# A change to a kernel

A Trainium2 kernel in Tile for eight cores. Each change is traced through the code before it is run; then its result is given, and at the end why.

## The inputs

From the reference program:

~~~python
kernel_name = 'mk_seq_preln_d1_jaxref_r8_2adf8d'
~~~

The reference program's inputs, by name, type and shape, before any split over the cores:

~~~text
L0_attn_x: bfloat16 [32, 256, 128]
L0_attn_w_in: bfloat16 [384, 128]
L0_attn_b_in: bfloat16 [384]
L0_attn_w_out: bfloat16 [128, 128]
L0_attn_b_out: bfloat16 [128]
L0_ffn_gate_w: bfloat16 [16, 128]
L0_ffn_e_bias: bfloat16 [16]
L0_ffn_gate_proj: bfloat16 [16, 64, 128]
L0_ffn_up_proj: bfloat16 [16, 64, 128]
L0_ffn_down_proj: bfloat16 [16, 128, 64]
L0_ffn_shared_gate_w: bfloat16 [64, 128]
L0_ffn_shared_up_w: bfloat16 [64, 128]
L0_ffn_shared_down_w: bfloat16 [128, 64]
~~~

## The kernel

This version passes the check below.

~~~python
import numpy as np
import ml_dtypes
import concourse.bass as bass
import concourse.tile as tile
from concourse import mybir
from concourse.libnrt import PhysicalAddress, logical_to_physical_core_id
from concourse.kernels.custom_comms.operand import get_peer_info
ACT = mybir.ActivationFunctionType
ALU = mybir.AluOpType
AX = mybir.AxisListType
BF = mybir.dt.bfloat16
F32 = mybir.dt.float32
NEG = -30000.0
SCALE = 1.0 / np.sqrt(8.0)
WIN = {
    0: (0, 0, 0, 160),
    1: (0, 160, 32, 160),
    2: (0, 320, 64, 160),
    3: (1, 0, 96, 160),
    4: (1, 160, 128, 128),
    7: (1, 288, 224, 32),
    5: (1, 320, 160, 96),
    6: (1, 416, 192, 64),
}
def input_shard_spec():
    return {"L0_attn_x": (("core_a", "core_b", "hbm"), None, None)}
def _consts():
    r = np.arange(128)
    ident = np.eye(128, dtype=np.float32)
    dlt = (r[:, None] % 32 == r[None, :] % 32).astype(np.float32)
    j = np.arange(32)
    diag = np.where((r[:, None] % 32) > j[None, :], NEG, 0.0)
    tail = np.where((r[:, None] % 32) < j[None, :], NEG, 0.0)
    mb = np.concatenate([diag, tail] * 4 + [diag] * 4, axis=1)
    onesb = (r[:, None] // 32 == np.arange(32)[None, :] // 8).astype(np.float32)
    cb = np.concatenate([ident, dlt, mb, onesb], axis=1).astype(ml_dtypes.bfloat16)
    hm = ((r[:, None] // 8) % 4 == np.arange(4)[None, :]).astype(np.float32)
    pm = (r[:, None] // 32 == np.arange(4)[None, :]).astype(np.float32)
    cf = np.concatenate([hm, pm], axis=1).astype(np.float32)
    return cb, cf
def kernel(tc, ins, outs):
    nc = tc.nc
    out = outs[0]
    x = ins["L0_attn_x"]
    w_in, b_in = ins["L0_attn_w_in"], ins["L0_attn_b_in"]
    w_out, b_out = ins["L0_attn_w_out"], ins["L0_attn_b_out"]
    gate_w, e_bias = ins["L0_ffn_gate_w"], ins["L0_ffn_e_bias"]
    gate_proj, up_proj, down_proj = ins["L0_ffn_gate_proj"], ins["L0_ffn_up_proj"], ins["L0_ffn_down_proj"]
    sgw, suw, sdw = ins["L0_ffn_shared_gate_w"], ins["L0_ffn_shared_up_w"], ins["L0_ffn_shared_down_w"]
    cb_np, cf_np = _consts()
    cb_d = nc.inline_tensor(cb_np, name="kconst_b")
    cf_d = nc.inline_tensor(cf_np, name="kconst_f")
    hd = np.arange(128) // 8
    sblk_d = nc.inline_tensor((hd[:, None] == hd[None, :]).astype(ml_dtypes.bfloat16), name="kconst_s")
    qi, ki = np.arange(256)[:, None], np.arange(256)[None, :]
    allow_d = nc.inline_tensor(((ki <= qi) & (ki >= qi - 128)).astype(ml_dtypes.bfloat16), name="kconst_a")
    wt_d = nc.dram_tensor("wt_scratch", [32, 512], BF)
    FLIM = 1.66
    V, G, S, T = nc.vector, nc.gpsimd, nc.scalar, nc.tensor
    ET = mybir.EngineType
    from contextlib import ExitStack
    with ExitStack() as es:
        cp = es.enter_context(tc.sbuf_pool(name="cp", bufs=1))
        wk = es.enter_context(tc.sbuf_pool(name="wk", bufs=3))
        pp = es.enter_context(tc.sbuf_pool(name="pp", bufs=9))
        hp = es.enter_context(tc.sbuf_pool(name="hp", bufs=2))
        up_ = es.enter_context(tc.sbuf_pool(name="up", bufs=8))
        h2p = es.enter_context(tc.sbuf_pool(name="h2p", bufs=8))
        ps_pv = es.enter_context(tc.psum_pool(name="ps_pv", bufs=1))
        ps_mm = es.enter_context(tc.psum_pool(name="ps_mm", bufs=3))
        es_sc = ExitStack()
        ps_sc = es_sc.enter_context(tc.psum_pool(name="ps_sc", bufs=2))
        def sb(shape, dt, name):
            return cp.tile(shape, dt, name=name)
        epst = sb([128, 1], F32, "epst")
        V.memset(epst[:], 1e-5)
        mhalf = sb([128, 2], F32, "mhalf")
        V.memset(mhalf[:], -0.5)
        tiny = sb([128, 1], F32, "tiny")
        V.memset(tiny[:], 1e-30)
        every = [sb([128, 8, 512 if n == 0 else 256], BF, f"every{n}") for n in range(3)]
        zz = sb([128, 512], BF, "zz")
        V.memset(zz[:], 0.0)
        def spin(n, cols=512, pool=None):
            t = (pool or ps_mm).tile([128, 512], F32, name="f" if pool else "mm")
            for _ in range(n):
                T.matmul(t[:, 0:cols], zz[:, 0:128], zz[:, 0:cols], start=True, stop=True)
        S.preload_act_table_set("natural_log_exp_and_others")
        xb = [sb([128, 2, 128], BF, f"xb{b}") for b in range(4)]
        xd = x.rearrange("b (p s) e -> b p s e", s=2)
        cb = sb([128, 672], BF, "cb")
        wi = sb([128, 3, 128], BF, "wi")
        nc.sync.dma_start(out=xb[0][:], in_=xd[0])
        nc.sync.dma_start(out=cb[:, 0:128], in_=cb_d[:, 0:128])
        nc.sync.dma_start(out=wi[:], in_=w_in.rearrange("(j p) h -> p j h", p=128))
        S.dma_start(out=cb[:, 128:672], in_=cb_d[:, 128:672])
        nc.sync.dma_start(out=xb[1][:], in_=xd[1])
        bi = sb([128, 3], BF, "bi")
        with nc.allow_non_contiguous_dma(reason="bias columns"):
            G.dma_start(out=bi[:], in_=b_in.rearrange("(j p) -> p j", p=128))
        bqr = sb([1, 128], BF, "bqr")
        G.dma_start(out=bqr[:], in_=b_in[None, 0:128])
        cf = sb([128, 8], F32, "cf")
        G.dma_start(out=cf[:], in_=cf_d[:, :])
        for b in (2, 3):
            nc.sync.dma_start(out=xb[b][:], in_=xd[b])
        wo = sb([128, 128], BF, "wo")
        nc.sync.dma_start(out=wo[:], in_=w_out[:, :])
        bob = sb([128, 128], BF, "bob")
        nc.sync.dma_start(out=bob[:], in_=b_out[None, :].to_broadcast([128, 128]))
        gp = sb([128, 8, 128], BF, "gp")
        nc.sync.dma_start(out=gp[:], in_=gate_proj.rearrange("(j e) i h -> (e i) j h", e=2))
        up = sb([128, 8, 128], BF, "up")
        nc.sync.dma_start(out=up[:], in_=up_proj.rearrange("(j e) i h -> (e i) j h", e=2))
        gw = sb([16, 128], BF, "gw")
        nc.sync.dma_start(out=gw[:], in_=gate_w[:, :])
        dp = sb([128, 16, 64], BF, "dp")
        with nc.allow_non_contiguous_dma(reason="128 byte runs"):
            nc.sync.dma_start(out=dp[:], in_=down_proj.rearrange("e h i -> h e i"))
        ebb = sb([128, 16], BF, "ebb")
        nc.sync.dma_start(out=ebb[:], in_=e_bias[None, :].to_broadcast([128, 16]))
        sgu = sb([128, 128], BF, "sgu")
        nc.sync.dma_start(out=sgu[0:64, :], in_=sgw[:, :])
        nc.sync.dma_start(out=sgu[64:128, :], in_=suw[:, :])
        sblk = sb([128, 128], BF, "sblk")
        nc.sync.dma_start(out=sblk[:], in_=sblk_d[:, :])
        sd = sb([128, 2, 64], BF, "sd")
        nc.sync.dma_start(out=sd[:, 0, :], in_=sdw[:, :])
        nc.sync.dma_start(out=sd[:, 1, :], in_=sdw[:, :])
        ident = cb[:, 0:128]
        dlt = cb[:, 128:256]
        mb = cb[:, 256:640]
        onesb = cb[:, 640:672]
        hm = cf[:, 0:4]
        pm = cf[:, 4:8]
        bif = sb([128, 3], F32, "bif")
        G.tensor_copy(bif[:], bi[:])
        identf = sb([128, 128], F32, "identf")
        G.tensor_copy(identf[:], ident)
        wiT = sb([128, 3, 128], BF, "wiT")
        woT = sb([128, 128], BF, "woT")
        gT = sb([128, 8, 128], BF, "gT")
        uT = sb([128, 8, 128], BF, "uT")
        dT = sb([128, 10, 128], BF, "dT")
        sT = sb([128, 4, 128], BF, "sT")
        gwT = sb([128, 16], F32, "gwT")
        G.memset(sT[:], 0.0)
        G.memset(dT[:, 8:10, :], 0.0)
        ebf = sb([128, 16], F32, "ebf")
        ebf2 = sb([128, 16], F32, "ebf2")
        gsb = [sb([128, 4, 10], F32, f"gsb{h}") for h in range(2)]
        tmb = [sb([128, 4, 20], F32, f"tmb{h}") for h in range(2)]
        for h in range(2):
            G.memset(gsb[h][:, :, 4:10], 3.0e38)
            G.memset(tmb[h][:, :, 16:20], 3.0e38)
        def tr4(srcs, dst, eng):
            n = len(srcs)
            pt = ps_mm.tile([128, 4, 128], BF, name="mm")
            for k, s_ in enumerate(srcs):
                T.transpose(pt[:, k, :], s_, ident)
            if eng == "a":
                S.copy(dst, pt[:, 0:n, :])
            else:
                V.tensor_copy(dst, pt[:, 0:n, :])
        def stats(src, n):
            st = wk.tile([128, n, 6], F32, name="st")
            mv = wk.tile([128, n, 2], F32, name="mv")
            for k in range(n):
                V.bn_stats(st[:, k, :], src[:, k, :])
            for k in range(n):
                V.bn_aggr(mv[:, k, :], st[:, k, :])
            return mv
        xn, xnT, QT, KB, VB = {}, {}, {}, {}, {}
        def ln1(bs):
            n = 2 * len(bs)
            mv = wk.tile([128, n, 2], F32, name=f"mv1{n}")
            st = wk.tile([128, n, 6], F32, name=f"st1{n}")
            for k in range(n):
                V.bn_stats(st[:, k, :], xb[bs[k // 2]][:, k % 2, :])
            for k in range(n):
                V.bn_aggr(mv[:, k, :], st[:, k, :])
            lnv = wk.tile([128, n, 1], F32, name=f"lnv1{n}")
            rst = wk.tile([128, n, 1], F32, name=f"rst1{n}")
            S.activation(lnv[:], mv[:, :, 1:2], ACT.Ln, bias=epst[:, 0:1])
            S.activation(rst[:], lnv[:], ACT.Exp, scale=-0.5)
            for m, b in enumerate(bs):
                t = sb([128, 2, 128], BF, f"xn{b}")
                for k in range(2):
                    i = 2 * m + k
                    (V if b == 0 else G).tensor_scalar(t[:, k, :], xb[b][:, k, :], mv[:, i, 0:1], rst[:, i, :],
                                                       ALU.subtract, ALU.mult)
                xn[b] = t
        def xT(b):
            pt = ps_mm.tile([128, 2, 128], BF, name="mm")
            for k in range(2):
                T.transpose(pt[:, k, :], xn[b][:, k, :], ident)
            t = sb([128, 256], BF, f"xnT{b}")
            V.tensor_copy(t[:].rearrange("e (p s) -> e s p", s=2), pt[:])
            xnT[b] = t
        def qk(b):
            t = xnT[b]
            k_ps = ps_mm.tile([128, 256], F32, name="mm")
            T.matmul(k_ps[:], wiT[:, 1, :], t[:], start=True, stop=True)
            q_ps = ps_mm.tile([128, 256], F32, name="mm")
            T.matmul(q_ps[:], wiT[:, 0, :], t[:], start=True, stop=True)
            kt = sb([128, 256], BF, f"KT{b}")
            S.copy(kt[:], k_ps[:])
            q = sb([128, 256], BF, f"QT{b}")
            S.activation(q[:], q_ps[:], ACT.Identity, bias=bif[:, 0:1])
            QT[b] = q
            kb = sb([128, 8, 4, 32], BF, f"KB{b}")
            for g in range(4):
                V.tensor_scalar(kb[:, :, g, :], kt[:].rearrange("p (k c) -> p k c", c=32), hm[:, g:g + 1], None, ALU.mult)
            KB[b] = kb
        def vst(b):
            v_ps = ps_mm.tile([128, 8, 32], F32, name="mm")
            wv4 = wiT[:, 2, :].rearrange("e (q g d) -> e g q d", g=4, d=8)
            for kk in range(8):
                for g in range(4):
                    T.matmul(v_ps[32 * g:32 * g + 32, kk, :], xnT[b][:, 32 * kk:32 * kk + 32], wv4[:, g],
                             start=True, stop=True, tile_position=(0, 32 * g), skip_group_check=True)
            vc = sb([128, 8, 32], BF, f"vc{b}")
            V.tensor_copy(vc[:], v_ps[:])
            vb = sb([128, 8, 4, 4, 8], BF, f"VB{b}")
            for g in range(4):
                (G if g % 2 else V).tensor_scalar(
                    vb[:, :, :, g, :], vc[:].rearrange("p k (q d) -> p k q d", d=8), pm[:, g:g + 1], None, ALU.mult)
            VB[b] = vb
        P = {}
        def scores(b, pair, half):
            sc = ps_sc.tile([128, 2, 512], F32, name="sc")
            first = True
            for kk in ((0, 1, 2) if half == 0 else (3, 4, 5, 6, 7)):
                _, off, q0, w = WIN[kk]
                for n in range(2):
                    i = 2 * pair + n
                    rs = slice(32 * i, 32 * i + 32)
                    T.matmul(sc[:, n, off:off + w], KB[b][rs, kk].rearrange("p g c -> p (g c)"),
                             QT[b][rs, q0:q0 + w], start=first, stop=False,
                             tile_position=(32 * i, 0), skip_group_check=True)
                first = False
            for part in range(1 if half == 0 else 2):
                for n in range(2):
                    i = 2 * pair + n
                    rs = slice(32 * i, 32 * i + 32)
                    if half == 0:
                        blk = sc[:, n, 0:480].rearrange("p (k t j) -> p k t j", t=5, j=32)[:, :, 0::4, :]
                        m = mb[rs, 0:192]
                    elif part == 0:
                        blk = sc[:, n, 0:320].rearrange("p (k t j) -> p k t j", t=5, j=32)[:, :, 0::4, :]
                        m = mb[rs, 192:320]
                    else:
                        blk = sc[:, n, 320:512].rearrange("p (k t j) -> p k t j", t=3, j=32)[:, :, 0, :]
                        m = mb[rs, 320:384]
                    T.matmul(blk, dlt[rs, :], m, start=False, stop=(half == 0 or part == 1),
                             tile_position=(32 * i, 0), skip_group_check=True)
            p = pp.tile([128, 2, 480], BF, name="P")
            S.activation(p[:], sc[:, :, 0:480], ACT.Exp, scale=float(SCALE))
            P[b, pair, half] = p
        at = {}
        pvt = {}
        def pvst(b):
            pv = ps_pv.tile([128, 2, 256], F32, name="pv")
            for c in range(2):
                for n, kk in enumerate((0, 5, 1, 2, 3, 4, 6, 7)):
                    _, off, q0, w = WIN[kk]
                    for i in range(4):
                        rs = slice(32 * i, 32 * i + 32)
                        lhs = onesb if c else VB[b][:, kk, i].rearrange("p g d -> p (g d)")
                        T.matmul(pv[rs, c, q0:q0 + w], lhs, P[b, i // 2, 0 if kk < 3 else 1][:, i % 2, off:off + w],
                                 start=(n == 0 and c == 0), stop=(n == 7 and c == 1),
                                 tile_position=(0, 32 * i), skip_group_check=True)
            pvt[b] = pv
        rect = {}
        def rec_act(b):
            rec = wk.tile([128, 256], F32, name="rec")
            S.activation(rec[:], pvt[b][:, 1, :], ACT.Ln)
            S.activation(rec[:], rec[:], ACT.Exp, scale=-1.0)
            rect[b] = rec
        def at_dve(b):
            a = wk.tile([128, 256], BF, name="at")
            V.tensor_mul(a[:], pvt[b][:, 0, :], rect[b][:])
            at[b] = a
        def recst(b):
            rec_act(b)
            at_dve(b)
        x2h = [sb([128, 4, 128], F32, f"x2{h}") for h in range(2)]
        x2 = [x2h[b // 2][:, 2 * (b % 2):2 * (b % 2) + 2, :] for b in range(4)]
        xr = [sb([128, 2, 128], F32, f"xr{b}") for b in range(4)]
        xf = {}
        opt = {}
        def o_mm(b):
            o_ps = ps_mm.tile([128, 2, 128], F32, name="mm")
            av = at[b][:].rearrange("e (p s) -> e s p", s=2)
            for s_ in range(2):
                T.matmul(o_ps[:, s_, :], av[:, s_, :], woT[:], start=(s_ == 0), stop=(s_ == 1), skip_group_check=True)
            opt[b] = o_ps
        def x2_dve(b, fill=None):
            V.tensor_add(x2[b], opt[b][:], xr[b][:])
            if fill:
                fill()
            st = wk.tile([128, 2, 6], F32, name="st")
            mv = wk.tile([128, 2, 2], F32, name="mv")
            for k in range(2):
                V.bn_stats(st[:, k, :], x2[b][:, k, :])
            if fill:
                fill()
            for k in range(2):
                V.bn_aggr(mv[:, k, :], st[:, k, :])
            lnv = wk.tile([128, 2, 1], F32, name="lnv")
            rst = wk.tile([128, 2, 1], F32, name="rst")
            G.tensor_scalar(lnv[:], mv[:, :, 1:2], 1e-5, None, ALU.add)
            G.tensor_tensor(rst[:], lnv[:], mhalf[:].unsqueeze(2), ALU.pow)
            lnq[b] = (mv, rst)
        def oproj(b):
            o_mm(b)
            x2_dve(b)
        lnq = {}
        def lnap(b):
            mv, rst = lnq[b]
            f = wk.tile([128, 2, 128], F32, name="xf")
            for k in range(2):
                V.tensor_scalar(f[:, k, :], x2[b][:, k, :], mv[:, k, 0:1], rst[:, k, :],
                                                         ALU.subtract, ALU.mult)
            xf[b] = f
        xhT = [sb([128, 512], BF, f"xhT{h}") for h in range(2)]
        loT = {}
        sc_t = [sb([128, 4, 16], F32, f"s{h}") for h in range(2)]
        def ln2T_pe(b):
            h, o = b // 2, (b % 2) * 256
            pt = ps_mm.tile([128, 2, 128], F32, name="mm")
            for k in range(2):
                T.transpose(pt[:, k, :], xf[b][:, k, :], identf[:])
            t = wk.tile([128, 256], F32, name="xf32")
            S.copy(t[:], pt[:].rearrange("p k t -> p (k t)"))
            loT[b] = t
        def cast(b, eng=V.tensor_copy):
            h, o = b // 2, (b % 2) * 256
            eng(xhT[h][:, o:o + 256], loT[b][:])
        def ln2T(b):
            ln2T_pe(b)
            cast(b)
        th_t = sb([128, 4, 16], F32, "th")
        lgs = {}
        def lg_mm(b):
            lg = ps_mm.tile([128, 2, 16], F32, name="mm")
            for k in range(2):
                T.matmul(lg[:, k, :], loT[b][:, 128 * k:128 * k + 128], gwT[:], start=(k == 0), stop=(k == 1),
                         skip_group_check=True)
            lgs[b] = lg
        def sig(b):
            lg = lgs[b]
            k = 2 * (b % 2)
            s = sc_t[b // 2][:, k:k + 2, :]
            if b < 2:
                e = wk.tile([128, 2, 16], F32, name="si")
                S.activation(e[:], lg[:], ACT.Exp, scale=-1.0)
                lgs[b] = e
            else:
                S.activation(th_t[:, k:k + 2, :], lg[:], ACT.Tanh, scale=0.5)
                si = wk.tile([128, 2, 16], F32, name="si")
                xg = wk.tile([128, 2, 16], F32, name="xg")
                S.activation(si[:], lg[:], ACT.Silu, bias=tiny[:, 0:1])
                S.activation(xg[:], lg[:], ACT.Identity, bias=tiny[:, 0:1])
                lgs[b] = (si, xg)
        def rcp(b):
            s = sc_t[b // 2][:, 2 * (b % 2):2 * (b % 2) + 2, :]
            if b < 2:
                V.tensor_scalar(s, lgs[b][:], 1.0, None, ALU.add)
                V.reciprocal(s, s)
            else:
                si, xg = lgs[b]
                V.reciprocal(xg[:], xg[:])
                G.tensor_mul(s, si[:], xg[:])
        def logits(b):
            lg_mm(b)
            sig(b)
        wts = [sb([128, 4, 16], BF, f"wts{h}") for h in range(2)]
        def gate(h, k0, n):
            s = sc_t[h][:, k0:k0 + n, :]
            f = wk.tile([128, n, 16], F32, name=f"f{n}")
            V.tensor_add(f[:], th_t[:, k0:k0 + n, :] if h else s,
                         (ebf2 if h else ebf)[:].unsqueeze(1).to_broadcast([128, n, 16]))
            yield
            f5 = f[:].rearrange("p t (g a c) -> p t g a c", g=4, c=2)
            mx = wk.tile([128, n, 4, 2], F32, name=f"mx{n}")
            q = wk.tile([128, n, 4, 3], F32, name=f"q{n}")
            V.tensor_max(mx[:], f5[:, :, :, :, 0], f5[:, :, :, :, 1])
            V.tensor_add(q[:, :, :, 0:2], f5[:, :, :, :, 0], f5[:, :, :, :, 1])
            yield
            V.tensor_add(q[:, :, :, 2], mx[:, :, :, 0], mx[:, :, :, 1])
            yield
            gs = gsb[h][:, k0:k0 + n, :]
            V.tensor_reduce(gs[:, :, 0:4], q[:], AX.X, ALU.max)
            yield
            g8 = wk.tile([128, n, 8], F32, name=f"g8{n}")
            gr = wk.tile([128, n, 10], F32, name=f"gr{n}")
            for k in range(n):
                V.max(g8[:, k, :], gs[:, k, :])
            yield
            for k in range(n):
                V.match_replace(gr[:, k, :], g8[:, k, :], gs[:, k, :], -3.0e38)
            yield
            gm = wk.tile([128, n, 4], F32, name=f"gm{n}")
            V.tensor_scalar(gm[:], gr[:, :, 0:4], -3.0e38, None, ALU.is_equal)
            yield
            tm = tmb[h][:, k0:k0 + n, :]
            V.tensor_mul(tm[:, :, 0:16].rearrange("p t (g c) -> p t g c", g=4),
                         f[:].rearrange("p t (g c) -> p t g c", g=4),
                         gm[:].unsqueeze(3).to_broadcast([128, n, 4, 4]))
            yield
            v8 = wk.tile([128, n, 8], F32, name=f"v8{n}")
            rp = wk.tile([128, n, 20], F32, name=f"rp{n}")
            for k in range(n):
                V.max(v8[:, k, :], tm[:, k, :])
            yield
            for k in range(n):
                V.match_replace(rp[:, k, :], v8[:, k, :], tm[:, k, :], -3.0e38)
            yield
            wsel = wk.tile([128, n, 16], F32, name=f"wsel{n}")
            V.scalar_tensor_tensor(wsel[:], rp[:, :, 0:16], -3.0e38, s, ALU.is_equal, ALU.mult)
            yield
            sm = wk.tile([128, n], F32, name=f"sm{n}")
            V.tensor_reduce(sm[:], wsel[:], AX.X, ALU.add)
            yield
            V.tensor_scalar(sm[:], sm[:], 1e-20, 0.4, ALU.add, ALU.mult)
            yield
            V.reciprocal(sm[:], sm[:])
            yield
            V.tensor_mul(wts[h][:, k0:k0 + n, :], wsel[:], sm[:].unsqueeze(2).to_broadcast([128, n, 16]))
        def adv(g, n=99):
            for _ in range(n):
                next(g, None)
        mine = [sb([128, 4, 128], BF, f"mine{h}") for h in range(2)]
        GROUPS = ((0, 2), (2, 2), (4, 2), (6, 1), (7, 1))
        hhs = {}
        h2s = {}
        hg = {}
        for h in range(2):
            for j, m in GROUPS:
                hg[h, j] = sb([128, m, 512], BF, f"hh{h}{j}"), sb([128, m, 512], BF, f"h2{h}{j}"), m
                for c in range(m):
                    hhs[h, j + c], h2s[h, j + c] = hg[h, j][0][:, c, :], hg[h, j][1][:, c, :]
        ys = {}
        pss = {}
        def gu(h, j):
            gu_pe(h, j)
            gu_act(h, j)
        def gu_pe(h, j):
            ps = []
            for c, W in enumerate((gT, uT)):
                t = ps_mm.tile([128, 512], F32, name="mm") if (h, j) in ((0, 8), (1, 3)) else ps_f.tile([128, 512], F32, name="f")
                if j < 8:
                    T.matmul(t[:], W[:, j, :], xhT[h][:], start=True, stop=True)
                else:
                    for a in range(2):
                        T.matmul(t[:, 0:256], sT[:, 2 * c + a, :], xhT[h][:, 256 * a:256 * a + 256],
                                 start=(a == 0), stop=(a == 1))
                ps.append(t)
            pss[h, j] = ps
        def gu_act(h, j):
            n = 512 if j < 8 else 256
            ps = pss[h, j]
            sg = up_.tile([128, 512], BF, name="sg")
            S.activation(sg[:, 0:n], ps[0][:, 0:n], ACT.Silu)
            if j == 8:
                hhs[h, 8] = hp.tile([128, 512], BF, name="hh")[:]
            hh = hhs[h, j]
            if (h, j) in ON_POOL:
                u = up_.tile([128, 512], BF, name="u")
                S.copy(u[:, 0:n], ps[1][:, 0:n])
                if (h, j) == (1, 7):
                    n = 256
                    todo[h, j] = hh[:, 256:], u[:, 256:], sg[:, 256:], 256
                G.tensor_mul(hh[:, 0:n], u[:, 0:n], sg[:, 0:n])
            else:
                todo[h, j] = (hh, ps[1], sg, n)
        todo = {}
        ON_POOL = {(0, j) for j in (0, 1, 2, 3, 4, 6)} | {(1, j) for j in (0, 2, 4, 5, 6, 7)}
        def gumul(h, j):
            if (h, j) in todo:
                hh, u, sg, n = todo[h, j]
                V.tensor_mul(hh[:, 0:n], u[:, 0:n], sg[:, 0:n])
        wbc = sb([128, 8, 512], BF, "wbc")
        wbc1 = sb([128, 8, 512], BF, "wbc1")
        wps = {}
        def wread(h, j, m, eng):
            src = wt_d[16 * h:16 * h + 16, :].rearrange("(e j) t -> e j t", e=2)[:, j:j + m].rearrange("e j t -> e (j t)")
            eng.dma_start(out=(wbc1 if h else wbc)[:, j:j + m, :].rearrange("p j t -> p (j t)"),
                          in_=src.unsqueeze(1).to_broadcast([2, 64, m * 512]))
        def wbcast(h, copy, n):
            pt = ps_mm.tile([16, 4, 128], BF, name="mm")
            for k in range(4):
                T.transpose(pt[:, k, :], wts[h][:, k, :], ident)
            wT = wk.tile([16, 512], BF, name="wT")
            copy(wT[:].rearrange("e (k t) -> e k t", k=4), pt[:])
            wd = wt_d[16 * h:16 * h + 16, :]
            nc.sync.dma_start(out=wd.rearrange("(e j) t -> j e t", e=2), in_=wT[:])
            dst = wbc1 if h else wbc
            for j, m in ((0, 4), (4, n - 4)):
                wread(h, j, m, nc.sync)
            for j in range(8):
                wps[h, j] = dst[:, j, :]
        def wtr(j, h=1):
            w_ps = ps_mm.tile([128, 2, 512], BF, name="mm")
            for c in range(2):
                for k in range(4):
                    for e in range(2):
                        i = 2 * (j + c) + e
                        T.transpose(w_ps[64 * e:64 * e + 64, c, 128 * k:128 * k + 128],
                                    wts[h][:, k, i:i + 1].to_broadcast([128, 64]), ident)
                wps[h, j + c] = w_ps[:, c, :]
        def weigh(h, j, lo=0, hi=512):
            V.tensor_mul(h2s[h, j][:, lo:hi], hhs[h, j][:, lo:hi], wps[h, j][:, lo:hi])
        def weighs(h, j):
            hh, h2, m = hg[h, j]
            V.tensor_mul(h2[:], hh[:], (wbc1 if h else wbc)[:, j:j + m, :])
        def down(h, j, first, last, bs=(0, 1)):
            if h not in ys:
                if h:
                    ys[h] = [pl.tile([128, 2, 128], F32, name=nm) for pl, nm in ((ps_pv, "pv"), (ps_mm, "mm"))]
                else:
                    y = ps_pv.tile([128, 4, 128], F32, name="pv")
                    ys[h] = [y[:, 0:2, :], y[:, 2:4, :]]
                    ys["all"] = y
            h2 = hhs[h, 8] if j == 8 else h2s[h, j]
            for b in bs:
                for k in range(2):
                    if j < 8:
                        l, r = h2[:, 256 * b + 128 * k:256 * b + 128 * k + 128], dT[:, j, :]
                    else:
                        l, r = h2[:, 128 * k:128 * k + 128], dT[:, 8 + b, :]
                    T.matmul(ys[h][b][:, k, :], l, r, start=(first and k == 0 and (b == 0 or h == 1)),
                             stop=(last and k == 1 and (b == 1 or h == 1)), skip_group_check=True)
            if last and not h:
                V.tensor_add(mine[0][:], ys["all"][:], x2h[0][:])
            elif last:
                for b in bs:
                    V.tensor_add(mine[1][:, 2 * b:2 * b + 2, :], ys[1][b][:], x2[2 + b])
        flag = sb([1, 1], mybir.dt.int32, "flag")
        def bound():
            g_ps = ps_mm.tile([128, 2, 128], F32, name="mm")
            T.matmul(g_ps[:, 0, :], wiT[:, 0, :], wiT[:, 0, :], start=True, stop=False, skip_group_check=True)
            T.matmul(g_ps[:, 0, :], bqr[:], bqr[:], start=False, stop=True, skip_group_check=True)
            T.matmul(g_ps[:, 1, :], wiT[:, 1, :], wiT[:, 1, :], start=True, stop=True, skip_group_check=True)
            gg = sb([128, 2, 128], F32, "gg")
            S.copy(gg[:], g_ps[:])
            return gg
        def bound1(gg):
            G.tensor_mul(gg[:, 0, :], gg[:, 0, :], gg[:, 1, :])
            G.tensor_mul(gg[:, 0, :], gg[:, 0, :], sblk[:])
        gr = sb([128, 1], BF, "grs")
        def bound2(gg):
            with nc.allow_low_precision(reason="a bound with 2% of room"):
                V.tensor_reduce(gr[:], gg[:, 0, :], AX.X, ALU.add)
        def bound3():
            f_ps = ps_mm.tile([1, 128], F32, name="mm")
            T.matmul(f_ps[:], gr[:], sblk[:], start=True, stop=True)
            yield
            fm = sb([1, 1], F32, "fm")
            V.tensor_reduce(fm[:], f_ps[:], AX.X, ALU.max)
            V.tensor_scalar(flag[:], fm[:], FLIM, None, ALU.is_gt)
        def prep_wo0():
            tr4([wo[:]], woT[:].unsqueeze(1), "a")
        def prep_wo():
            bvb = sb([128, 128], BF, "bvb")
            G.tensor_copy(bvb[:], bi[:, 2:3].to_broadcast([128, 128]))
            c_ps = ps_mm.tile([128, 128], F32, name="mm")
            T.matmul(c_ps[:], bvb[:], woT[:], start=True, stop=True)
            crow = sb([128, 128], F32, "crow")
            V.tensor_add(crow[:], c_ps[:], bob[:])
            for b in range(4):
                G.tensor_add(xr[b][:], xb[b][:], crow[:].unsqueeze(1).to_broadcast([128, 2, 128]))
            pt = ps_mm.tile([128, 16], BF, name="mm")
            T.transpose(pt[:], gw[:], ident[0:16, 0:16])
            V.tensor_copy(gwT[:], pt[:])
            G.tensor_copy(ebf[:], ebb[:])
            G.tensor_scalar(ebf2[:], ebb[:], 2.0, 1.0, ALU.mult, ALU.add)
        def prep_g(c):
            tr4([gp[:, 4 * c + k, :] for k in range(4)], gT[:, 4 * c:4 * c + 4, :], "d")
        def prep_u(c):
            tr4([up[:, 4 * c + k, :] for k in range(4)], uT[:, 4 * c:4 * c + 4, :], "d")
        def prep_d(c):
            tr4([dp[:, 8 * c + 2 * k:8 * c + 2 * k + 2, :].rearrange("h e i -> h (e i)") for k in range(4)],
                dT[:, 4 * c:4 * c + 4, :], "d")
        def prep_s():
            pt = ps_mm.tile([128, 2, 128], BF, name="mm")
            T.transpose(pt[:, 0, :], sgu[:], ident)
            T.transpose(pt[:, 1, :], sd[:].rearrange("h c i -> h (c i)"), ident)
            V.tensor_copy(sT[:, 0::2, 0:64], pt[:, 0, :].rearrange("p (c i) -> p c i", c=2))
            V.tensor_copy(sT[:, 1::2, 64:128], pt[:, 0, :].rearrange("p (c i) -> p c i", c=2))
            V.tensor_copy(dT[0:64, 8, :], pt[0:64, 1, :])
            V.tensor_copy(dT[64:128, 9, :], pt[64:128, 1, :])
        with tc.manual_schedule(engines={ET.PE, ET.Activation}):
            es_d = ExitStack()
            ln1([0])
            spin(7)
            tr4([wi[:, k, :] for k in range(3)], wiT[:], "a")
            spin(2)
            xT(0)
            gg = bound()
            ln1([1, 2, 3])
            spin(1)
            qk(0)
            prep_g(0)
            spin(4)
            scores(0, 0, 0)
            scores(0, 0, 1)
            vst(0)
            prep_g(1)
            spin(1)
            scores(0, 1, 0)
            xT(1)
            prep_wo0()
            spin(2)
            qk(1)
            scores(0, 1, 1)
            spin(1)
            prep_wo()
            vst(1)
            prep_u(0)
            xT(2)
            spin(1)
            scores(1, 0, 0)
            scores(1, 0, 1)
            pvst(0)
            recst(0)
            spin(1)
            scores(1, 1, 0)
            qk(2)
            prep_u(1)
            vst(2)
            spin(1)
            scores(1, 1, 1)
            oproj(0)
            xT(3)
            scores(2, 0, 0)
            scores(2, 0, 1)
            pvst(1)
            recst(1)
            spin(1)
            scores(2, 1, 0)
            qk(3)
            prep_d(0)
            lnap(0)
            vst(3)
            scores(2, 1, 1)
            bound1(gg)
            oproj(1)
            ln2T(0)
            prep_s()
            scores(3, 0, 0)
            scores(3, 0, 1)
            logits(0)
            rcp(0)
            pvst(2)
            es_d.enter_context(tc.manual_schedule(engines={ET.DVE}))
            rec_act(2)
            lnap(1)
            scores(3, 1, 0)
            at_dve(2)
            prep_d(1)
            ln2T_pe(1)
            scores(3, 1, 1)
            es_sc.close()
            ps_f = es.enter_context(tc.psum_pool(name="ps_f", bufs=4))
            o_mm(2)
            x2_dve(2)
            cast(1)
            logits(1)
            pvst(3)
            rec_act(3)
            rcp(1)
            bound2(gg)
            lnap(2)
            ln2T_pe(2)
            g0 = gate(0, 0, 4)
            adv(g0, 1)
            gu(0, 0)
            at_dve(3)
            o_mm(3)
            adv(g0, 2)
            x2_dve(3, lambda: adv(g0, 1))
            logits(2)
            gu(0, 1)
            g1 = gate(1, 0, 2)
            adv(g0, 4)
            lnap(3)
            gu_pe(0, 2)
            ln2T_pe(3)
            gu_act(0, 2)
            rcp(2)
            for _ in range(7):
                adv(g0, 1)
                adv(g1, 1)
            logits(3)
            cast(2, S.copy)
            wbcast(0, S.copy, 8)
            gu(0, 3)
            cast(3, S.copy)
            adv(g1, 3)
            g2 = gate(1, 2, 2)
            gu(0, 4)
            for _ in range(6):
                adv(g2, 1)
                adv(g1, 1)
            rcp(3)
            gu(0, 5)
            adv(g2, 4)
            gumul(0, 5)
            adv(g2)
            gu(0, 6)
            gu(0, 7)
            gu(0, 8)
            gumul(0, 8)
            gu(1, 0)
            wbcast(1, V.tensor_copy, 6)
            gumul(0, 7)
            gu(1, 1)
            gumul(1, 1)
            bd = bound3()
            adv(bd, 1)
            gu(1, 2)
            gu(1, 3)
            weighs(0, 0)
            gu(1, 4)
            down(0, 8, True, False)
            for j in (0, 2, 4):
                if j:
                    weighs(0, j)
                down(0, j, False, False)
                down(0, j + 1, False, False)
            weigh(0, 6)
            down(0, 6, False, False)
            weigh(0, 7)
            gumul(1, 3)
            adv(bd)
            down(0, 7, False, True)
            gu(1, 5)
            wread(1, 6, 2, S)
            gu(1, 6)
            gu(1, 7)
            gu(1, 8)
            for j in (0, 2, 4):
                weighs(1, j)
            for j in (0, 1, 2):
                down(1, j, j == 0, False)
            gumul(1, 8)
            for j in (3, 4, 5, 8):
                down(1, j, False, False)
            weigh(1, 6)
            gumul(1, 7)
            for b in range(2):
                weigh(1, 7, 256 * b, 256 * b + 256)
            for b in range(2):
                down(1, 6, False, False, (b,))
            for b in range(2):
                down(1, 7, False, True, (b,))
            es_d.close()
        od = out.rearrange("(r h b) (p s) e -> h p r b (s e)", r=8, h=2, s=2)
        land = [nc.dram_tensor(f"land{h}", [128, 8, 512], BF) for h in range(2)]
        def send(sends, eng, own, barrier=None):
            for arm in tc.SwitchCoreId(list({ET.Pool, eng})):
                me = arm.logical % 8
                def pa_of(r):
                    phys = logical_to_physical_core_id(arm.logical - me + r, arm.node_id_4)
                    return PhysicalAddress.from_phys(phys, node_id=arm.node_id_4)
                if not me:
                    if barrier:
                        cc.wait_entry_barrier(synchronizes=barrier)
                    own()
                for to0, src, sem, then in sends:
                    if me:
                        to = get_peer_info(arm.pa, pa_of(0))
                        cc.remote_dma(to0[:, me, :], src, remote_sem=sem, pid=to.peer_pid,
                                      routing_id=to.peer_routing_id, dma_engine_mask=to.peer_dma_mask)
                    else:
                        n = sum(get_peer_info(pa_of(r), arm.pa).peer_dma_mask.bit_count() for r in range(1, 8))
                        cc.wait_inc(sem, n, acquire=[to0])
                        then()
        def store_own(eng, h, b0, nb):
            eng.dma_start(out=od[h][:, 0, b0:b0 + nb],
                          in_=mine[h][:, 2 * b0:2 * b0 + 2 * nb, :].rearrange("p (b s) e -> p b (s e)", s=2))
        def store(eng, h, b0, nb, frm):
            for b in range(nb):
                eng.dma_start(out=od[h][:, 1:8, b0 + b], in_=frm[:, 1:8, 256 * b:256 * b + 256])
        sl = es.enter_context(tc.sbuf_pool(name="sl", bufs=1))
        def slow():
            al = sl.tile([128, 2, 256], BF, name="al")
            G.dma_start(out=al[:], in_=allow_d[:, :].rearrange("(n p) k -> p n k", p=128))
            ad = sl.tile([128, 2, 256], F32, name="ad")
            V.tensor_scalar(ad[:], al[:], -1.0, 1e38, ALU.add, ALU.mult)
            for b in range(4):
                v_ps = ps_mm.tile([128, 2, 128], F32, name="mm")
                for k in range(2):
                    T.matmul(v_ps[:, k, :], xnT[b][:, 128 * k:128 * k + 128], wiT[:, 2, :], start=True, stop=True,
                             skip_group_check=True)
                vn = sl.tile([128, 2, 128], BF, name="vn")
                V.tensor_copy(vn[:], v_ps[:])
                a = wk.tile([128, 256], BF, name="at")
                for qb in range(2):
                    atn = sl.tile([128, 128], BF, name="atn")
                    for i in range(4):
                        rs = slice(32 * i, 32 * i + 32)
                        sm = sl.tile([128, 8, 4, 32], F32, name="sm")
                        for t in range(2):
                            s_ps = ps_f.tile([128, 4, 4, 32], F32, name="f")
                            T.matmul(s_ps[:], QT[b][rs, 128 * qb:128 * qb + 128], KB[b][rs, 4 * t:4 * t + 4],
                                     start=True, stop=True, tile_position=(32 * i, 0))
                            for src, op in ((al, V.tensor_mul), (ad, V.tensor_add)):
                                m = src[:, qb, 128 * t:128 * t + 128].rearrange("p (k c) -> p k c", c=32)
                                d = sm[:, 4 * t:4 * t + 4]
                                op(d, s_ps[:] if src is al else d, m.unsqueeze(2).to_broadcast([128, 4, 4, 32]))
                        mx = sl.tile([128, 4], F32, name="mx")
                        V.tensor_reduce(mx[:], sm[:].rearrange("p k g c -> p g k c"), AX.XY, ALU.max)
                        V.tensor_scalar(mx[:], mx[:], -float(SCALE), None, ALU.mult)
                        p = sl.tile([128, 4, 8, 32], BF, name="p")
                        for g in range(4):
                            S.activation(p[:, g], sm[:, :, g, :], ACT.Exp, scale=float(SCALE), bias=mx[:, g:g + 1])
                        den = sl.tile([128, 4], F32, name="den")
                        V.tensor_reduce(den[:], p[:], AX.XY, ALU.add)
                        V.reciprocal(den[:], den[:])
                        pts = []
                        for t in range(2):
                            pt = ps_mm.tile([128, 4, 128], BF, name="mm")
                            for g in range(4):
                                T.transpose(pt[:, g, :], p[:, g, 4 * t:4 * t + 4].rearrange("p k c -> p (k c)"), ident)
                            pc = sl.tile([128, 4, 128], BF, name=f"pc{t}")
                            V.tensor_copy(pc[:], pt[:])
                            pts.append(pc)
                        a_ps = ps_pv.tile([128, 4, 8], F32, name="pv")
                        for g in range(4):
                            c = 32 * i + 8 * g
                            for t in range(2):
                                T.matmul(a_ps[:, g, :], pts[t][:, g, :], vn[:, t, c:c + 8], start=(t == 0), stop=(t == 1),
                                         skip_group_check=True)
                        V.tensor_mul(atn[:, rs].rearrange("p (g d) -> p g d", d=8), a_ps[:],
                                     den[:].unsqueeze(2).to_broadcast([128, 4, 8]))
                    tr4([atn[:]], a[:, 128 * qb:128 * qb + 128].unsqueeze(1), "d")
                at[b] = a
                oproj(b)
                lnap(b)
                ln2T(b)
                logits(b)
                rcp(b)
            ys.clear()
            for h in range(2):
                adv(gate(h, 0, 4))
                for j in (8, 0, 1, 2, 3, 4, 5, 6, 7):
                    gu(h, j)
                    gumul(h, j)
                    if j < 8:
                        if j % 2 == 0:
                            wtr(j, h)
                        weigh(h, j)
                    down(h, j, j == 8, j == 7)
        pieces = [(0, 0, 2, every[0][:]), (1, 0, 1, every[1][:]), (1, 1, 1, every[2][:])]
        shared = [e[:] for e in every] + [l[:] for l in land]
        with tc.collective(replica_groups=[list(range(8))], shared_outs=shared, sems=5) as cc:
            def piece(n):
                h, b0, nb, e = pieces[n]
                src = mine[h][:, 2 * b0:2 * b0 + 2 * nb, :].rearrange("p k e -> p (k e)")
                return e, src, cc.sems[n], lambda: store(nc.sync, h, b0, nb, e)
            send([piece(0)], ET.SP, lambda: store_own(nc.sync, 0, 0, 2), shared)
            send([piece(1), piece(2)], ET.SP, lambda: [store_own(nc.sync, 1, b, 1) for b in range(2)])
            fl = nc.values_load(flag[:], min_val=0, max_val=1)
            with tc.If(fl == 1, preferred_fallthrough_block=False):
                slow()
                send([(land[h][:], mine[h][:].rearrange("p k e -> p (k e)"), cc.sems[3 + h],
                       lambda h=h: store(G, h, 0, 2, land[h])) for h in range(2)], ET.Pool,
                     lambda: [store_own(G, h, 0, 2) for h in range(2)])
~~~

## The check

Each version is built for the chip and then run in the instruction-level simulator with its race detector on. The run must end, and the outputs must be finite and agree with the reference within bounds. A version can fail by a data race, a semaphore race, a deadlock, NaN or inf, wrong values, a read of memory that it has not written, or a refusal by the build. The simulator fills memory that was never written with NaN and refuses most reads of bytes that still belong to an earlier tile. Tile gives a tile its slot at its first write; tiles of one tag take their slots in the order in which the code first writes them, while other ready work may be reordered; a deadlock over slots is found when the kernel is built.

## Change 1, to the kernel above

~~~diff
--- before.py
+++ after.py
@@ -484,18 +484,18 @@
         wbc = sb([128, 8, 512], BF, "wbc")
         wbc1 = sb([128, 8, 512], BF, "wbc1")
         wps = {}
+        wTs = {}
         def wread(h, j, m, eng):
-            src = wt_d[16 * h:16 * h + 16, :].rearrange("(e j) t -> e j t", e=2)[:, j:j + m].rearrange("e j t -> e (j t)")
-            eng.dma_start(out=(wbc1 if h else wbc)[:, j:j + m, :].rearrange("p j t -> p (j t)"),
-                          in_=src.unsqueeze(1).to_broadcast([2, 64, m * 512]))
+            src = wTs[h][:].rearrange("(e j) t -> e j t", e=2)[:, j:j + m]
+            eng.dma_start(out=(wbc1 if h else wbc)[:, j:j + m, :],
+                          in_=src.unsqueeze(1).to_broadcast([2, 64, m, 512]))
         def wbcast(h, copy, n):
             pt = ps_mm.tile([16, 4, 128], BF, name="mm")
             for k in range(4):
                 T.transpose(pt[:, k, :], wts[h][:, k, :], ident)
             wT = wk.tile([16, 512], BF, name="wT")
             copy(wT[:].rearrange("e (k t) -> e k t", k=4), pt[:])
-            wd = wt_d[16 * h:16 * h + 16, :]
-            nc.sync.dma_start(out=wd.rearrange("(e j) t -> j e t", e=2), in_=wT[:])
+            wTs[h] = wT
             dst = wbc1 if h else wbc
             for j, m in ((0, 4), (4, n - 4)):
                 wread(h, j, m, nc.sync)
~~~

### Trace

1. The diff in order.
 - `wTs = {}` is a new dict, keyed by h.
 - In `wread`, the source moves from DRAM `wt_d` to the SBUF tile `wTs[h]` (16 partitions × 512 bf16). It is viewed as `(e j) t -> e j t` with e=2 and broadcast to [2, 64, m, 512]. The destination becomes `wbc`/`wbc1[:, j:j+m, :]`, without the flattening.
 - In `wbcast`, the store of `wT` into `wd` goes and `wTs[h] = wT` comes. Tag "wT" in pool `wk` (bufs=3) now feeds the reads directly. No PSUM tile, explicit semaphore or pool is altered.

2. Names and lifetime. Is `wTs[h]` set before use? `wTs[h] = wT` stands above the loop `for j, m in ((0, 4), (4, n - 4))`. The late `wread(1, 6, 2, S)` follows `wbcast(1, V.tensor_copy, 6)` in the code. Only two "wT" tiles are made (h=0 and h=1) against three slots, so neither takes the other's slot. Tile tracks the copy as the writer and each DMA as a reader. The name question closes on the assignment.

3. Removed waits. The store to `wt_d` had to finish before the reads from it. The reads now depend on `copy(wT[:]...)`, a tracked write to a tile. `wt_d` is left with no writer and no reader. Nothing is unordered here.

4. Shapes. For h=0, the calls are j=0, m=4 and j=4, m=4. For h=1 they are (0,4), (4,2) and then (6,2) on the Activation queue. The source has 2·64·m·512 elements and the destination 128·m·512: 262144 each for m=4, and 131072 each for m=2. Different ranks with equal counts were already used in the passing read ([2, 64, m*512] into [128, m*512]). The counts agree.

5. Which expert sits in which row of `wT`? `T.transpose(pt[:, k, :], wts[h][:, k, :], ident)` puts column i of `wts` on partition i, and the copy keeps partitions. Row i of `wT` is therefore expert i.

6. What did the removed store do? Its destination was `wd.rearrange("(e j) t -> j e t", e=2)`, walked j outer and e inner, while `wT` was walked by row i. Row i = 2j+e went to DRAM row 8e+j. Examples: row 0 to 0, row 1 to 8, row 2 to 1, row 7 to 11, row 15 to 15. The store was a permutation as well as a bounce.

7. What must a read return? `gp` is loaded as `(j e) i h -> (e i) j h` with e=2, so slice j holds expert 2j on partitions 0-63 and expert 2j+1 on 64-127. `wtr` says the same with `i = 2 * (j + c) + e`. The old read of DRAM row 8e+j returned expert 2j+e, as needed.

8. What does the new read return? The view `(e j)` with e=2 selects row 8e+j of `wT`, which by step 5 is expert 8e+j. By hand: j=0 gives experts 0 and 8, where 0 and 1 are needed; j=3 gives 3 and 11, where 6 and 7 are needed; j=7 gives 7 and 15, where 14 and 15 are needed. Only (e=0, j=0) and (e=1, j=7) are right: 2 of 16.

9. Does anything downstream undo this? `weighs` multiplies `hh` by `wbc[:, j:j + m, :]` directly, and `weigh` uses `wps[h, j] = dst[:, j, :]`. `dT` keeps the order of pairs 2j, 2j+1. Nothing reorders, so routed outputs carry other experts' gate weights, in both halves.

10. Is the SBUF source addressed as its view suggests? Dim 0 steps 8 partitions, while the later m dim steps one partition. The Trainium skill's DMA page says such a view builds and runs, but the DGE takes the partition from dim 0 only and applies later steps along that partition's row. By that account every slice after the first of each read would read past the 1024 bytes of `wT`, into neighbouring `wk` bytes, possibly never written. Whether the simulator walks the view flat or as the chip does is not shown.

11. Weighing. The lost permutation is certain on every schedule, and either addressing gives wrong weights. With flat addressing the values are finite and wrong; with the chip's addressing the first report may instead be a read of foreign or unwritten bytes, and a refusal by the builder is less likely. The forecast is finite wrong values in the routed experts' contribution.

Verdict before the run: it gives wrong values (chance of passing: 4 in 100).

### Result

The version read memory that it had not written, or went out of bounds.

~~~text
concourse.bass_interp.WorkerFailure: Worker process crashed during simulation: 1 (exit code 1), 2 (exit code 1), 3 (exit code 1), 4 (exit code 1), 5 (exit code 1), 6 (exit code 1), 7 (exit code 1), 8 (exit code 1)
Worker 1 raised ValueError: wT_1337: access pattern [[4096, 2], [0, 64], [1, 2048]] at element offset 0, with 2-byte elements, spans bytes [0, 4096) of each partition, counted from the tensor's first byte there, but the tensor's bytes there are [0, 1024). On trn2 a run past the end does not wrap into the next partition: it lands on whatever is allocated after the tensor in the same one. Keep the access inside the tensor, or allocate one tensor that covers the whole range
(The other workers' errors are in this exception's `raised`, and on stderr.)
~~~

## Trying a fix

Step 10 found the fault: `wT_1337`'s later step of one row merged into `[1, 2048]`, 4096 bytes against 1024. Step 8's lost permutation lies in the same `(e j)` view. Each j needs its own read of adjacent rows 2j, 2j+1, keeping e in dim 0.

~~~diff
--- before.py
+++ after.py
@@ -487,7 +487,8 @@
         wTs = {}
         def wread(h, j, m, eng):
-            src = wTs[h][:].rearrange("(e j) t -> e j t", e=2)[:, j:j + m]
-            eng.dma_start(out=(wbc1 if h else wbc)[:, j:j + m, :],
-                          in_=src.unsqueeze(1).to_broadcast([2, 64, m, 512]))
+            for c in range(j, j + m):
+                src = wTs[h][2 * c:2 * c + 2, :]
+                eng.dma_start(out=(wbc1 if h else wbc)[:, c, :],
+                              in_=src.unsqueeze(1).to_broadcast([2, 64, 512]))
         def wbcast(h, copy, n):
             pt = ps_mm.tile([16, 4, 128], BF, name="mm")
~~~

Each source becomes two partitions, a zero step of 64 and 512 elements inside the row, so it spans exactly 1024 bytes. Rows 2c and 2c+1 reach partitions 0-63 and 64-127, as `gp` requires. Each read carries 65536 elements on both sides. The new risk is sixteen small DMAs instead of four, with more completions to track, and the still untested SBUF source of a partition broadcast. The tile tracking covers both, so a pass is likely. Chance of passing: 88 in 100.

The patched version passed the check.

The run confirms that the two-row reads of `wTs[h]` stay in bounds and that the outputs agree, though the patched version was not run on a chip. It cures the fault and keeps the direct SBUF read, giving up one DMA over several j. The forecast's "instead of four" is false: `wread` issued five, now sixteen. The row order was not tested alone.

## Why change 1 failed

By the message and the Trainium skill's DMA page, an SBUF-side DMA takes its partition from dim 0 alone, and later dims run along that partition's row. Before the change the regrouping was done on `wt_d` in DRAM, and the store into it also put the pairs in order. A chip would go wrong too: the page reports, measured on trn2, that such a DMA builds, runs and mis-addresses.

The trace in hindsight. Step 10 held the cause of the failure, and step 11 ranked it second. Step 11's forecast of finite wrong values, which the verdict repeats, was false: the run stopped before any output was compared. Step 10 closed with "Whether the simulator walks the view flat or as the chip does is not shown", which was fair for the simulator, but the cited rule settles the chip's addressing. The message shows that the simulator holds to the same rule and refuses the access for running past the tensor's bytes, whether or not the bytes beyond were written.

Step 4 ended on "The counts agree" after multiplying sizes. It did not split partition steps from row steps.

Step 8 assumes flat addressing. Under the rule, the read at j=0 starts on partitions 0 and 8 and only its first 512 elements are gate rows, so "2 of 16" holds for the flat walk alone.

The lost permutation of step 6 is a second fault by the code, but no run showed it alone. The patched version takes rows 2c and 2c+1 together, so it mends the addressing and the pairing with one slice.

To carry over. When either side of a DMA moves from DRAM to an SBUF tile, write out its access pattern and check that only dim 0 steps partitions and that the later dims stay inside the tensor's own bytes in one partition. A destination walked through a DGE shape register may step partitions in later dims. Also check whether the removed copy permuted rows.
